# A change to a kernel

A Trainium2 kernel in Tile for eight cores. Each change is traced through the code before it is run; then its result is given, and at the end why.

## The inputs

From the reference program:

~~~python
kernel_name = 'mk_flamingo_gated_d1_seqx_r4_d8b72b'
~~~

The reference program's inputs, by name, type and shape, before any split over the cores:

~~~text
x: bfloat16 [8, 512, 256]
ctx_1024: bfloat16 [8, 1024, 256]
g_xattn: bfloat16 [1]
g_ffn: bfloat16 [1]
L0_xattn_cos: bfloat16 [1024, 32]
L0_xattn_sin: bfloat16 [1024, 32]
L0_xattn_ln_lat_g: bfloat16 [256]
L0_xattn_ln_lat_b: bfloat16 [256]
L0_xattn_ln_ctx_g: bfloat16 [256]
L0_xattn_ln_ctx_b: bfloat16 [256]
L0_xattn_Wq: bfloat16 [256, 1024]
L0_xattn_Wkv: bfloat16 [256, 2048]
L0_xattn_Wo: bfloat16 [1024, 256]
L0_xattn_bo: bfloat16 [256]
L0_ffn_router_w: bfloat16 [64, 256]
L0_ffn_correction_bias: bfloat16 [64]
L0_ffn_up_w: bfloat16 [64, 256, 128]
L0_ffn_down_w: bfloat16 [64, 128, 256]
L0_ffn_shared_up_w: bfloat16 [256, 512]
L0_ffn_shared_down_w: bfloat16 [512, 256]
~~~

## The kernel

This version passes the check below.

~~~python
from contextlib import ExitStack
import concourse.bass as bass
import concourse.tile as tile
from concourse import mybir
from concourse.masks import make_identity
F32 = mybir.dt.float32
BF = mybir.dt.bfloat16
ACT = mybir.ActivationFunctionType
ALU = mybir.AluOpType
AX = mybir.AxisListType
PSUM = bass.MemoryType.PSUM
DRAM = bass.MemoryType.DRAM
CLIP = 11.0
E_LO = 2.789468092868925e-10
R_MAX_BITS = 0x49742400
EPS = 1e-5
def input_shard_spec():
    b = ("core_a", "core_b", "hbm")
    return {"x": (b, None, None), "ctx_1024": (b, None, None)}
def run(tc, ins, outs, safe, fxp):
    nc = tc.nc
    V, S, G, T, SY = nc.vector, nc.scalar, nc.gpsimd, nc.tensor, nc.sync
    out = outs[0]
    def after(ins_, dep):
        tc.add_manual_dep(ins_.ins, dep.ins.name,
                          mybir.DependencyInfo(mybir.DependencyClass.Sync, mybir.DependencyReason.DATA),
                          reason="pace the load")
    es = ExitStack()
    con = es.enter_context(tc.tile_pool(name="con", bufs=1))
    pp = es.enter_context(tc.tile_pool(name="pp", bufs=2, space=PSUM))
    dr = es.enter_context(tc.tile_pool(name="dr", bufs=1, space=DRAM))
    eb = ExitStack()
    pb = eb.enter_context(tc.tile_pool(name="pb", bufs=1, side="right"))
    wb = eb.enter_context(tc.tile_pool(name="wb", bufs=2, side="right"))
    ea = ExitStack()
    pa = ea.enter_context(tc.tile_pool(name="pa", bufs=1))
    wa = ea.enter_context(tc.tile_pool(name="wa", bufs=2))
    idf = con.tile([128, 128], F32, name="idf")
    idb = con.tile([128, 128], BF, name="idb")
    make_identity(nc, idf[:])
    G.tensor_copy(idb[:], idf[:])
    mhalf = con.tile([128, 4], F32, name="mhalf")
    V.memset(mhalf[:], -0.5)
    warm = con.tile([128, 2], F32, name="warm")
    S.activation(warm[:], mhalf[:, 0:2], ACT.Exp)
    kT = pb.tile([128, 8, 1024], BF, name="kT")
    zw = kT[:, 0, 0:512]
    V.memset(zw, 0.0)
    sgn = con.tile([128, 1], F32, name="sgn")
    for r in range(4):
        V.memset(sgn[r * 32:(r + 1) * 32, :], -1.0 if r % 2 == 0 else 1.0)
    ctx = pa.tile([128, 8, 256], BF, name="ctx")
    x = pa.tile([128, 4, 256], BF, name="x")
    wkv = pa.tile([128, 2, 2048], BF, name="wkv")
    wq = pb.tile([128, 2, 1024], BF, name="wq")
    wo = con.tile([128, 8, 256], BF, name="wo")
    cs = pa.tile([128, 2, 8, 32], BF, name="cs")
    lnp = pa.tile([128, 4, 2], BF, name="lnp")
    gts = con.tile([128, 2], BF, name="gts")
    bo = pa.tile([128, 256], BF, name="bo")
    rw = con.tile([64, 256], BF, name="rw")
    cbias = con.tile([128, 64], BF, name="cbias")
    upw = con.tile([128, 64, 2, 128], BF, name="upw")
    dnw = con.tile([128, 64, 256], BF, name="dnw")
    suw = con.tile([128, 2, 512], BF, name="suw")
    sdw = con.tile([128, 4, 256], BF, name="sdw")
    cin = ins["ctx_1024"][0, :, :].rearrange("(p i) d -> p i d", i=8)
    for c in range(4):
        SY.dma_start(out=ctx[:, 2 * c:2 * c + 2, :], in_=cin[:, 2 * c:2 * c + 2, :])
    S.dma_start(out=cs[:, 0], in_=ins["L0_xattn_cos"][:, :].rearrange("(p i) d -> p i d", i=8))
    S.dma_start(out=cs[:, 1], in_=ins["L0_xattn_sin"][:, :].rearrange("(p i) d -> p i d", i=8))
    S.dma_start(out=x[:], in_=ins["x"][0, :, :].rearrange("(p i) d -> p i d", i=4))
    for j, nm in enumerate(("ln_ctx_g", "ln_ctx_b", "ln_lat_g", "ln_lat_b")):
        G.dma_start(out=lnp[:, j, :], in_=ins["L0_xattn_" + nm][:].rearrange("(p h) -> p h", h=2))
    wkvv = ins["L0_xattn_Wkv"][:, :].rearrange("(p h) c -> p h c", h=2)
    wqv = ins["L0_xattn_Wq"][:, :].rearrange("(p h) c -> p h c", h=2)
    SY.dma_start(out=wkv[:, :, 0:512], in_=wkvv[:, :, 0:512])
    SY.dma_start(out=wq[:, :, 0:512], in_=wqv[:, :, 0:512])
    SY.dma_start(out=wkv[:, :, 1024:1536], in_=wkvv[:, :, 1024:1536])
    SY.dma_start(out=wkv[:, :, 512:1024], in_=wkvv[:, :, 512:1024])
    SY.dma_start(out=wkv[:, :, 1536:2048], in_=wkvv[:, :, 1536:2048])
    SY.dma_start(out=wq[:, :, 512:1024], in_=wqv[:, :, 512:1024])
    SY.dma_start(out=gts[:, 0:1], in_=ins["g_xattn"][None, :].to_broadcast([128, 1]))
    SY.dma_start(out=gts[:, 1:2], in_=ins["g_ffn"][None, :].to_broadcast([128, 1]))
    SY.dma_start(out=bo[:], in_=ins["L0_xattn_bo"][None, :].to_broadcast([128, 256]))
    def late_loads():
        SY.dma_start(out=cbias[:], in_=ins["L0_ffn_correction_bias"][None, :].to_broadcast([128, 64]))
        SY.dma_start(out=rw[:], in_=ins["L0_ffn_router_w"][:, :])
        SY.dma_start(out=wo[:], in_=ins["L0_xattn_Wo"][:, :].rearrange("(k p) c -> p k c", p=128))
        SY.dma_start(out=suw[:], in_=ins["L0_ffn_shared_up_w"][:, :].rearrange("(p h) c -> p h c", h=2))
        SY.dma_start(out=sdw[:], in_=ins["L0_ffn_shared_down_w"][:, :].rearrange("(k p) c -> p k c", p=128))
    def load_experts(c, dep):
        e0 = c * 8
        a = G.dma_start(out=upw[:, e0:e0 + 8],
                        in_=ins["L0_ffn_up_w"][e0:e0 + 8].rearrange("e (p h) c -> p e h c", h=2))
        b = G.dma_start(out=dnw[:, e0:e0 + 8], in_=ins["L0_ffn_down_w"][e0:e0 + 8].rearrange("e p c -> p e c"))
        after(a, dep)
        after(b, dep)
    from concourse.mybir import EngineType as ET
    es.enter_context(tc.manual_schedule(engines={ET.PE, ET.Activation, ET.DVE}))
    def ln_stats(pool, src, tiles, nm):
        n = len(tiles)
        st = pool.tile([128, n, 6], F32, name=nm + "st")
        mv = pool.tile([128, n, 2], F32, name=nm + "mv")
        for k, i in enumerate(tiles):
            V.bn_stats(st[:, k, :], src[:, i, :])
        for k in range(n):
            V.bn_aggr(mv[:, k, :], st[:, k, :])
        return mv
    ln32 = pa.tile([128, 4, 2], F32, name="ln32")
    chat = pa.tile([128, 8, 256], BF, name="chat")
    ctxT = pa.tile([128, 2, 1024], BF, name="ctxT")
    latT = pb.tile([128, 2, 512], BF, name="latT")
    cs4 = pa.tile([128, 2, 8, 4, 32], BF, name="cs4")
    for c in range(2):
        S.copy(cs4[:, c], cs[:, c].unsqueeze(2).to_broadcast([128, 8, 4, 32]))
    csT = pa.tile([128, 2, 1024], BF, name="csT")
    def cs_half(c, half):
        pt = pp.tile([128, 512], BF, name="pt", tag="gen")
        for i in range(4):
            T.transpose(pt[:, i * 128:(i + 1) * 128], cs4[:, c, half * 4 + i].rearrange("p r d -> p (r d)"), idb[:])
        S.copy(csT[:, c, half * 512:(half + 1) * 512], pt[:])
    csp = {}
    def cs_tr(half):
        pt = csp[half] = pp.tile([128, 512], BF, name="ptc", tag="sc")
        for i in range(4):
            T.transpose(pt[:, i * 128:(i + 1) * 128], cs4[:, 1, half * 4 + i].rearrange("p r d -> p (r d)"), idb[:])
    def cs_ev(half):
        V.tensor_scalar(csT[:, 1, half * 512:(half + 1) * 512], csp[half][:], sgn[:, 0:1], None, ALU.mult)
    lst = {}
    def stats(q):
        mv = ln_stats(pa, ctx, (2 * q, 2 * q + 1), f"c{q}")
        ve = pa.tile([128, 2], F32, name=f"cve{q}")
        V.tensor_scalar(ve[:], mv[:, :, 1], EPS, None, ALU.add)
        rs = pa.tile([128, 2], F32, name=f"crs{q}")
        G.tensor_tensor(rs[:], ve[:], mhalf[:, 0:2], ALU.pow)
        lst[q] = (mv, rs)
    def hat(q):
        mv, rs = lst[q]
        for k in range(2):
            i = 2 * q + k
            V.tensor_scalar(chat[:, i, :], ctx[:, i, :], mv[:, k, 0:1], rs[:, k:k + 1], ALU.subtract, ALU.mult)
    def ctx_tr(q):
        pt = pp.tile([128, 2, 256], BF, name="pt", tag="gen")
        for h in range(2):
            for k in range(2):
                T.transpose(pt[:, h, k * 128:(k + 1) * 128], chat[:, 2 * q + k, h::2], idb[:])
        for h in range(2):
            S.activation(ctxT[:, h, q * 256:(q + 1) * 256], pt[:, h, :], ACT.Identity,
                         bias=ln32[:, 1, h:h + 1], scale=ln32[:, 0, h:h + 1])
    xst = {}
    def x_stats():
        mv = ln_stats(pa, x, range(4), "x")
        ve = pa.tile([128, 4], F32, name="xve")
        V.tensor_scalar(ve[:], mv[:, :, 1], 1.0 + EPS, EPS * EPS, ALU.mult, ALU.add)
        rs = pa.tile([128, 4], F32, name="xrs")
        G.tensor_tensor(rs[:], ve[:], mhalf[:], ALU.pow)
        xst[0] = (mv, rs)
    xhat = pa.tile([128, 4, 256], BF, name="xhat")
    def x_hat():
        mv, rs = xst[0]
        for i in range(4):
            V.tensor_scalar(xhat[:, i, :], x[:, i, :], mv[:, i, 0:1], rs[:, i:i + 1], ALU.subtract, ALU.mult)
    def lat_half(h):
        pt = pp.tile([128, 512], BF, name="ptl", tag="sc")
        for i in range(4):
            T.transpose(pt[:, i * 128:(i + 1) * 128], xhat[:, i, h::2], idb[:])
        if h == 0:
            S.activation(latT[:, h, :], pt[:], ACT.Identity, bias=ln32[:, 3, h:h + 1], scale=ln32[:, 2, h:h + 1])
        else:
            V.tensor_scalar(latT[:, h, :], pt[:], ln32[:, 2, h:h + 1], ln32[:, 3, h:h + 1], ALU.mult, ALU.add)
    th = con.tile([128, 2], F32, name="th")
    vv = pb.tile([128, 8, 16, 65], BF, name="vv")
    G.memset(vv[:, :, :, 64:65], 1.0)
    qT = pb.tile([128, 8, 512], BF, name="qT")
    attnT = [con.tile([128, 8, 256], BF, name=f"attnT{i}") for i in range(2)]
    po_, rot = {}, [0]
    def ptile(nm):
        rot[0] += 1
        if not po_ and rot[0] % 3 == 0:
            return pp.tile([128, 512], F32, name=nm, tag="y", bufs=1)
        return pp.tile([128, 512], F32, name=nm, tag="gen")
    def vpiece(c, st, act=False):
        pv = ptile("pv")
        for h in range(2):
            T.matmul(pv[:], ctxT[:, h, st * 128:(st + 1) * 128], wkv[:, h, 1024 + c * 512:1024 + (c + 1) * 512],
                     start=(h == 0), stop=(h == 1))
        dst = vv[:, st, c * 8:(c + 1) * 8, 0:64]
        s_ = pv[:].rearrange("p (a b) -> p a b", b=64)
        if act or st % 2 == 0:
            S.copy(dst, s_)
        else:
            V.tensor_copy(dst, s_)
    krs = {}
    def kpiece(p, c):
        if c == 0:
            krs[p] = wa.tile([128, 1024], BF, name="kr")
        kr = krs[p]
        pk = ptile("pk")
        for h in range(2):
            T.matmul(pk[:], wkv[:, h, p * 128:(p + 1) * 128], ctxT[:, h, c * 512:(c + 1) * 512],
                     start=(h == 0), stop=(h == 1))
        S.copy(kr[:, c * 512:(c + 1) * 512], pk[:])
        if c == 1:
            ks = wa.tile([128, 1024], BF, name="ks")
            krs[p] = (kr, ks)
            for b in range(4):
                o = b ^ 1
                (SY if b % 2 == 0 else G).dma_start(out=ks[b * 32:(b + 1) * 32, :], in_=kr[o * 32:(o + 1) * 32, :])
    def qpiece(p, hf):
        pq = ptile("pq") if hf == 0 else pp.tile([128, 512], F32, name="pq", tag="gen")
        n0 = hf * 256
        for h in range(2):
            T.matmul(pq[:, 0:256], wq[:, h, p * 128:(p + 1) * 128], latT[:, h, n0:n0 + 256], start=(h == 0), stop=(h == 1))
        V.tensor_copy(qT[:, p, n0:n0 + 256], pq[:, 0:256])
    def rope1(p):
        t1 = wa.tile([128, 1024], BF, name="t1")
        dep = V.tensor_tensor(t1[:], krs[p][0][:], csT[:, 0, :], ALU.mult)
        if p >= 3:
            load_experts(p - 3, dep)
        krs[p] = (t1, krs[p][1])
    def rope2(p):
        t1, ks = krs[p]
        t2 = wa.tile([128, 1024], BF, name="t2")
        V.tensor_tensor(t2[:], ks[:], csT[:, 1, :], ALU.mult)
        krs[p] = (t1, t2)
    def rope3(p):
        t1, t2 = krs.pop(p)
        V.tensor_tensor(kT[:, p, :], t1[:], t2[:], ALU.add)
    rcs = con.tile([128, 2, 8, 2, 2, 1], F32, name="rcs")
    sc_, pe_, pc_, av_, at_ = {}, {}, {}, {}, {}
    def dec(g):
        return g // 32, (g // 4) % 8, g % 4
    def qk(g):
        hf, p, u = dec(g)
        sc = pp.tile([128, 2, 2, 256], F32, name="sc", tag="sc")
        for s2 in range(2):
            st = 2 * u + s2
            for hh in range(2):
                a = hh * 64
                T.matmul(sc[:, hh, s2, :], kT[a:a + 64, p, st * 128:(st + 1) * 128],
                         qT[a:a + 64, p, hf * 256:hf * 256 + 256], start=True, stop=True)
        sc_[g] = sc
    def expo(g):
        sc = sc_.pop(g)
        pe = wb.tile([128, 2, 2, 256], BF, name="pe", bufs=3)
        S.activation(pe[:], sc[:], ACT.Exp, bias=-CLIP, scale=0.125)
        pe_[g] = pe
    def clip(g):
        pc = wb.tile([128, 2, 2, 256], BF, name="pc", bufs=4)
        V.tensor_scalar(pc[:], pe_.pop(g)[:], 1.0, E_LO, ALU.min, ALU.max)
        pc_[g] = pc
    def avm(g):
        hf, p, u = dec(g)
        if u == 0:
            av_[0] = pp.tile([128, 2, 2, 65], F32, name="av", tag="av", bufs=1)
        av, pc = av_[0], pc_.pop(g)
        for s2 in range(2):
            for hh in range(2):
                for nt in range(2):
                    T.matmul(av[:, hh, nt, :], pc[:, hh, s2, nt * 128:(nt + 1) * 128],
                             vv[:, 2 * u + s2, 2 * p + hh, :], start=(u + s2 + hh + nt == 0),
                             stop=(u == 3 and s2 == 1), skip_group_check=True)
        if u == 3:
            rc = rcs[:, hf, p]
            V.reciprocal(rc, av[:, :, :, 64:65])
            attn = wb.tile([128, 2, 2, 64], BF, name="attn")
            V.tensor_tensor(attn[:].rearrange("p n h d -> p h n d"), av[:, :, :, 0:64],
                            rc.to_broadcast([128, 2, 2, 64]), ALU.mult)
            at_[g] = attn
    def fin(g):
        hf, p, u = dec(g)
        attn = at_.pop(g)
        pt = pp.tile([128, 256], BF, name="pta", tag="gen")
        for nt in range(2):
            T.transpose(pt[:, nt * 128:(nt + 1) * 128], attn[:, nt].rearrange("p h d -> p (h d)"), idb[:])
        V.tensor_copy(attnT[hf][:, p, :], pt[:])
    def wo_acc(hf, p):
        if p == 0:
            po_[hf] = pp.tile([128, 2, 256], F32, name="po", tag="y", bufs=1)
        for nt in range(2):
            T.matmul(po_[hf][:, nt, :], attnT[hf][:, p, nt * 128:(nt + 1) * 128], wo[:, p, :],
                     start=(p + nt == 0), stop=(p == 7), skip_group_check=True)
    def exact(hf):
        for p in range(8):
            attn = wb.tile([128, 2, 2, 64], BF, name="attn")
            for hh in range(2):
                a = hh * 64
                for nt in range(2):
                    n0 = hf * 256 + nt * 128
                    sc = pp.tile([128, 2, 512], F32, name="sc", tag="sc")
                    for c in range(2):
                        T.matmul(sc[:, c, :], qT[a:a + 64, p, n0:n0 + 128], kT[a:a + 64, p, c * 512:(c + 1) * 512],
                                 start=True, stop=True)
                    sc1 = sc[:].rearrange("p a b -> p (a b)")
                    cl = wb.tile([128, 1024], F32, name="cl", bufs=1)
                    V.tensor_scalar(cl[:], sc1, 8.0 * CLIP, -8.0 * CLIP, ALU.min, ALU.max)
                    nm = wb.tile([128, 1], F32, name="nm")
                    V.tensor_reduce(nm[:], cl[:], AX.X, ALU.max)
                    V.tensor_scalar(nm[:], nm[:], -0.125, None, ALU.mult)
                    pe = wb.tile([128, 1024], BF, name="pe")
                    S.activation(pe[:], cl[:], ACT.Exp, bias=nm[:, 0:1], scale=0.125)
                    pt = pp.tile([128, 1024], BF, name="pt", tag="gen")
                    for st in range(8):
                        T.transpose(pt[:, st * 128:(st + 1) * 128], pe[:, st * 128:(st + 1) * 128], idb[:])
                    pc = wb.tile([128, 1024], BF, name="pc")
                    V.tensor_copy(pc[:], pt[:])
                    av = pp.tile([128, 65], F32, name="av", tag="av", bufs=1)
                    for st in range(8):
                        T.matmul(av[:], pc[:, st * 128:(st + 1) * 128], vv[:, st, 2 * p + hh, :],
                                 start=(st == 0), stop=(st == 7))
                    rr = wb.tile([128, 1], F32, name="rr")
                    V.reciprocal(rr[:], av[:, 64:65])
                    V.tensor_scalar(attn[:, nt, hh, :], av[:, 0:64], rr[:, 0:1], None, ALU.mult)
            at_[hf * 32 + p * 4] = attn
            fin(hf * 32 + p * 4)
            wo_acc(hf, p)
    def spin(n):
        pz = pp.tile([128, 512], F32, name="pz", tag="av", bufs=1)
        for _ in range(n):
            T.matmul(pz[:], zw[:, 0:128], zw, start=True, stop=True)
    spin(9)
    S.copy(ln32[:, 0:2], lnp[:, 0:2])
    stats(0)
    stats(1)
    hat(0)
    ctx_tr(0)
    cs_half(0, 0)
    spin(1)
    stats(2)
    hat(1)
    ctx_tr(1)
    cs_half(0, 1)
    stats(3)
    hat(2)
    cs_tr(0)
    ctx_tr(2)
    hat(3)
    cs_tr(1)
    ctx_tr(3)
    kpiece(0, 0)
    x_stats()
    S.copy(ln32[:, 2:4], lnp[:, 2:4])
    cs_ev(0)
    cs_ev(1)
    kpiece(0, 1)
    vpiece(0, 0, True)
    vpiece(0, 1, True)
    vpiece(0, 2, True)
    x_hat()
    rope1(0)
    lat_half(0)
    lat_half(1)
    kpiece(1, 0)
    rope2(0)
    qpiece(0, 0)
    kpiece(1, 1)
    rope3(0)
    vpiece(0, 3)
    late_loads()
    S.activation(th[:], gts[:], ACT.Tanh)
    xb = con.tile([128, 4, 256], F32, name="xb")
    def make_xb():
        tbo = pa.tile([128, 256], F32, name="tbo", tag="tbo")
        V.tensor_scalar(tbo[:], bo[:], th[:, 0:1], None, ALU.mult)
        dep = G.tensor_tensor(xb[:], x[:], tbo[:].unsqueeze(1).to_broadcast([128, 4, 256]), ALU.add)
        load_experts(6, dep)
        load_experts(7, dep)
    fills = {}
    def put(slot, *fs):
        fills.setdefault(slot, []).extend(fs)
    lates = {}
    def late(slot, *fs):
        lates.setdefault(slot, []).extend(fs)
    put(0, lambda: vpiece(0, 4))
    late(0, lambda: rope1(1))
    late(1, lambda: rope2(1))
    late(1, lambda: rope3(1))
    put(1, lambda: vpiece(0, 5), lambda: kpiece(2, 0))
    put(2, lambda: kpiece(2, 1), lambda: qpiece(1, 0))
    late(3, lambda: rope1(2))
    late(5, lambda: rope2(2))
    late(5, lambda: rope3(2))
    put(3, lambda: vpiece(0, 6))
    put(4, lambda: vpiece(0, 7))
    put(5, lambda: qpiece(2, 0))
    for p in range(3, 8):
        put(4 * p - 9, lambda p=p: kpiece(p, 0))
        put(4 * p - 8, lambda p=p: kpiece(p, 1))
        put(4 * p - 6, lambda p=p: qpiece(p, 0))
        late(6 if p == 3 else 4 * p - 7, lambda p=p: rope1(p))
        late(4 * p - 5, lambda p=p: rope2(p))
        late(4 * p - 5, lambda p=p: rope3(p))
    for i, s0 in enumerate((6, 9, 10, 13, 14, 17, 18, 21)):
        put(s0, lambda i=i: vpiece(1, i))
    for p in range(8):
        put(28 + 4 * p, lambda p=p: qpiece(p, 1))
    late(27, make_xb)
    rT = con.tile([128, 2, 64], F32, name="rT")
    rwf = pa.tile([64, 256], F32, name="rwf", tag="tbo")
    def make_rT():
        pt = pp.tile([128, 2, 64], F32, name="ptr", tag="gen")
        for h in range(2):
            T.transpose(pt[:, h, :], rwf[:, h::2], idf[0:64, 0:64])
        V.tensor_copy(rT[:], pt[:])
    late(24, lambda: load_experts(5, V.tensor_copy(rwf[:], rw[:])))
    put(26, make_rT)
    x1 = con.tile([128, 4, 256], F32, name="x1")
    xTb = [con.tile([128, 2, 256], BF, name=f"xTb{i}") for i in range(2)]
    cBs = {}
    def trans(hf, pool, pf):
        mv1 = pf.tile([128, 2, 2], F32, name=f"mv1{hf}")
        st1 = pf.tile([128, 2, 6], F32, name=f"st1{hf}")
        vt = pf.tile([128, 2], F32, name=f"vt{hf}")
        frs = pf.tile([128, 2], F32, name=f"frs{hf}")
        def x1_(nt):
            V.scalar_tensor_tensor(x1[:, 2 * hf + nt, :], po_[hf][:, nt, :], th[:, 0:1], xb[:, 2 * hf + nt, :],
                                   ALU.mult, ALU.add)
        def bn_(nt):
            V.bn_stats(st1[:, nt, :], x1[:, 2 * hf + nt, :])
        x1_(0)
        yield
        x1_(1)
        yield
        bn_(0)
        yield
        bn_(1)
        V.bn_aggr(mv1[:, 0, :], st1[:, 0, :])
        V.bn_aggr(mv1[:, 1, :], st1[:, 1, :])
        V.tensor_scalar(vt[:], mv1[:, :, 1], EPS, None, ALU.add)
        G.tensor_tensor(frs[:], vt[:], mhalf[:, 0:2], ALU.pow)
        yield
        yield
        xn = pf.tile([128, 2, 256], F32, name="xn", tag="xn")
        for i in range(2):
            V.tensor_scalar(xn[:, i, :], x1[:, 2 * hf + i, :], mv1[:, i, 0:1], frs[:, i:i + 1],
                            ALU.subtract, ALU.mult)
            yield
        xTf = pf.tile([128, 2, 256], F32, name="xTf", tag="xTf")
        pt = pp.tile([128, 2, 256], F32, name="ptf", tag="gen")
        for h in range(2):
            for i in range(2):
                T.transpose(pt[:, h, i * 128:(i + 1) * 128], xn[:, i, h::2], idf[:])
        yield
        for h in range(2):
            V.tensor_copy(xTf[:, h], pt[:, h])
            yield
        G.tensor_copy(xTb[hf][:], xTf[:])
        plg = pp.tile([128, 2, 64], F32, name="plg", tag="gen")
        for i in range(2):
            for h in range(2):
                T.matmul(plg[:, i, :], xTf[:, h, i * 128:(i + 1) * 128], rT[:, h, :], start=(h == 0), stop=(h == 1))
        tl = lambda n, *sh, dt=F32: pf.tile([128, *sh], dt, name=n, tag="r_" + n)
        sco = tl("sco", 2, 64)
        S.activation(sco[:], plg[:], ACT.Exp, scale=-1.0)
        yield
        sfc = tl("sfc", 2, 64)
        V.tensor_scalar(sco[:], sco[:], 1.0, None, ALU.add)
        yield
        V.reciprocal(sco[:, 0, :], sco[:, 0, :])
        yield
        V.reciprocal(sco[:, 1, :], sco[:, 1, :])
        G.tensor_tensor(sfc[:], sco[:], cbias[:].unsqueeze(1).to_broadcast([128, 2, 64]), ALU.add)
        yield
        a = sfc[:].rearrange("p i (g e) -> p (i g) e", e=8)
        t8 = tl("t8", 16, 8)
        for k in range(16):
            V.max(t8[:, k, :], a[:, k, :])
            if k % 4 == 3:
                yield
        gs = tl("gs", 2, 8)
        V.tensor_tensor(gs[:].rearrange("p i g -> p (i g)"), t8[:, :, 0], t8[:, :, 1], ALU.add)
        g8 = tl("g8", 2, 8)
        for i in range(2):
            V.max(g8[:, i, :], gs[:, i, :])
        gm = tl("gm", 2, 8)
        V.tensor_tensor(gm[:], gs[:], g8[:, :, 3:4].to_broadcast([128, 2, 8]), ALU.is_ge)
        yield
        msk = tl("msk", 2, 64)
        V.tensor_tensor(msk[:].rearrange("p i (g e) -> p (i g) e", e=8), a,
                        gm[:].rearrange("p i g -> p (i g)").unsqueeze(2).to_broadcast([128, 16, 8]), ALU.mult)
        m8, rp = tl("m8", 2, 8), tl("rep", 2, 64)
        for i in range(2):
            V.max(m8[:, i, :], msk[:, i, :])
        yield
        for i in range(2):
            V.match_replace(rp[:, i, :], m8[:, i, :], msk[:, i, :], -1e30)
        w = tl("w", 2, 64)
        V.tensor_tensor(w[:], rp[:], msk[:], ALU.is_lt)
        yield
        V.tensor_tensor(w[:], w[:], sco[:], ALU.mult)
        ws = tl("ws", 2)
        V.tensor_reduce(ws[:], w[:], AX.X, ALU.add)
        yield
        V.tensor_scalar(ws[:], ws[:], 1e-20, 0.4, ALU.add, ALU.mult)
        wr = tl("wr", 2, 1)
        V.reciprocal(wr[:, :, 0], ws[:])
        cmb = tl("cmb", 2, 64, dt=BF)
        V.tensor_tensor(cmb[:], w[:], wr[:].to_broadcast([128, 2, 64]), ALU.mult)
        yield
        yield
        pc = pp.tile([64, 256], BF, name="pcT", tag="gen")
        for i in range(2):
            T.transpose(pc[:, i * 128:(i + 1) * 128], cmb[:, i, :], idb[:])
        yield
        cT = con.tile([64, 256], BF, name="cT")
        V.tensor_copy(cT[:], pc[:])
        cd = dr.tile([64, 256], BF, name=f"cd{hf}")
        SY.dma_start(out=cd[:], in_=cT[:])
        cB = pool.tile([128, 64, 256], BF, name=f"cB{hf}")
        cBs[hf] = cB
        e0 = 0
        for n in (2, 2, 4, 8, 8, 8, 8, 8, 8, 8):
            SY.dma_start(out=cB[:, e0:e0 + n, :], in_=cd[e0:e0 + n, :].unsqueeze(0).to_broadcast([128, n, 256]))
            e0 += n
    NE = 68
    pools = {}
    class Ffn:
        def __init__(self, t0, nt, steps, ytag, lag):
            self.t0, self.nt, self.blocks, self.lag = t0, nt, steps, lag
            self.y, self.ytag = None, ytag
            self.j = 0
            self.hs, self.qs = {}, {}
        def up(self, j):
            bl, tag, pool = self.blocks[j]
            work = pools[pool]
            n, hf, N = len(bl), self.t0 // 2, self.nt * 128
            n0 = (self.t0 % 2) * 128
            sc = pp.tile([128, n, N], F32, name="u", tag=tag)
            for k, b in enumerate(bl):
                for h in range(2):
                    wt = suw[:, h, b * 128:(b + 1) * 128] if b < 4 else upw[:, b - 4, h, :]
                    T.matmul(sc[:, k, :], wt, xTb[hf][:, h, n0:n0 + N], start=(h == 0), stop=(h == 1))
            r = work.tile([128, n, N], BF, name="r")
            S.activation(r[:], sc[:], ACT.Relu)
            if bl[-1] < 4:
                hh = work.tile([128, n, N], BF, name="hh")
                if pool == "f":
                    S.activation(hh[:], r[:], ACT.Square)
                else:
                    V.tensor_tensor(hh[:], r[:], r[:], ALU.mult)
                self.hs[j] = hh
            else:
                q = work.tile([128, n, N], BF, name="q")
                if hf == 0 and pool == "f" and j % 2:
                    S.activation(q[:], r[:], ACT.Square)
                else:
                    V.tensor_tensor(q[:], r[:], r[:], ALU.mult)
                self.qs[j] = q
        def mul(self, j):
            if j not in self.qs:
                return
            bl, tag, pool = self.blocks[j]
            n, hf, N = len(bl), self.t0 // 2, self.nt * 128
            n0 = (self.t0 % 2) * 128
            hh = pools[pool].tile([128, n, N], BF, name="hh")
            V.tensor_tensor(hh[:], self.qs.pop(j)[:], cBs[hf][:, bl[0] - 4:bl[0] - 4 + n, n0:n0 + N], ALU.mult)
            self.hs[j] = hh
        def down(self, j):
            hh = self.hs.pop(j)
            if self.y is None:
                self.y = pp.tile([128, self.nt, 256], F32, name=f"y{self.t0}", tag=self.ytag, bufs=1)
            for k, b in enumerate(self.blocks[j][0]):
                wt = sdw[:, b, :] if b < 4 else dnw[:, b - 4, :]
                for i in range(self.nt):
                    T.matmul(self.y[:, i, :], hh[:, k, i * 128:(i + 1) * 128], wt,
                             start=(b == 0 and i == 0), stop=(b == NE - 1), skip_group_check=True)
        def step(self):
            nj = len(self.blocks)
            j = self.j
            if j >= nj + self.lag:
                return False
            if self.lag > 1 and 1 <= j <= nj:
                self.mul(j - 1)
            if j < nj:
                self.up(j)
            if self.lag == 1 and j < nj:
                self.mul(j)
            if j >= self.lag:
                self.down(j - self.lag)
            self.j += 1
            return True
        def finish(self, flag=False):
            while self.step():
                pass
            t0, nt = self.t0, self.nt
            n = nt * 256
            yo = con.tile([128, n + (2 if flag else 0)], BF, name=f"yo{t0}")
            V.scalar_tensor_tensor(yo[:, 0:n], self.y[:].rearrange("p a b -> p (a b)"), th[:, 1:2],
                                   x1[:, t0:t0 + nt, :].rearrange("p a b -> p (a b)"), ALU.mult, ALU.add)
            if flag:
                V.tensor_reduce(yo[:, n:n + 2], rcs[:].rearrange("p a b c d o -> p a (b c d o)"), AX.X, ALU.max)
            return yo
    def emit(t0, nt, yo):
        n = nt * 256
        w = yo.shape[1]
        ev = pg.tile([128, 8, w], BF, name=f"ev{t0}", tag=f"ev{nt}")
        with tc.collective(replica_groups=[list(range(8))], shared_outs=[ev[:]], sems=1) as cc:
            (recv,) = cc.sems
            inc = cc.remote_dma_broadcast_einops(ev[:], yo[:], remote_sem=recv, repeat="R p f -> S p R f")
            cc.wait_inc(recv, inc, acquire=[ev[:]])
        SY.dma_start(out=out[:, :, :].rearrange("r (p i) d -> p r (i d)", i=4)[:, :, t0 * 256:t0 * 256 + n],
                     in_=ev[:, :, 0:n])
        return ev
    def close():
        eg.close()
        ef.close()
        es.close()
    if safe:
        for s in sorted(set(fills) | set(lates)):
            for f in fills.get(s, []) + lates.get(s, []):
                f()
        ea.close()
        ef = ExitStack()
        pf = ef.enter_context(tc.tile_pool(name="pf", bufs=1, reuse_waits="tile"))
        wf = ef.enter_context(tc.tile_pool(name="wf", bufs=3, reuse_waits="tile"))
        exact(0)
        for _ in trans(0, pf, pf):
            pass
        exact(1)
        eb.close()
        eg = ExitStack()
        pg = eg.enter_context(tc.tile_pool(name="pg", bufs=1, side="right", reuse_waits="tile"))
        wg = eg.enter_context(tc.tile_pool(name="wg", bufs=3, side="right", reuse_waits="tile"))
        pools["g"] = wg
        for _ in trans(1, pg, pf):
            pass
        for t0 in (0, 2):
            f = Ffn(t0, 2, [(list(range(b, b + 4)), "sc", "g") for b in range(0, NE, 4)], "y", 1)
            emit(t0, 2, f.finish())
        close()
        return None
    LAG = 4
    st = {}
    fA = Ffn(0, 2, [([2 * j, 2 * j + 1], "sc", "f") for j in range(34)], "av", 2)
    for g in range(64):
        if g == 34:
            ea.close()
            ef = ExitStack()
            pf = ef.enter_context(tc.tile_pool(name="pf", bufs=1, reuse_waits="tile"))
            wf = ef.enter_context(tc.tile_pool(name="wf", bufs=3, reuse_waits="tile"))
            pools["f"] = wf
            st["t"] = trans(0, pf, pf)
        if g % 2 == 0:
            qk(g)
            qk(g + 1)
        expo(g)
        for f in fills.get(g, ()):
            f()
        if g >= 1:
            clip(g - 1)
        if g % 4 == 1 and g >= 9:
            fin(g - 6)
        if g >= LAG:
            avm(g - LAG)
        if g % 4 == 2 and g >= 10:
            wo_acc(*dec(g - 7)[0:2])
        for f in lates.get(g, ()):
            f()
        if g >= 39:
            next(st["t"], None)
    next(st["t"], None)
    clip(63)
    fA.up(0)
    fA.up(1)
    avm(60)
    fin(59)
    avm(61)
    avm(62)
    avm(63)
    wo_acc(1, 6)
    fA.up(2)
    fin(63)
    fA.down(0)
    wo_acc(1, 7)
    fA.j = 3
    eb.close()
    eg = ExitStack()
    pg = eg.enter_context(tc.tile_pool(name="pg", bufs=1, side="right", reuse_waits="tile"))
    wg = eg.enter_context(tc.tile_pool(name="wg", bufs=3, side="right", reuse_waits="tile"))
    pools["g"] = wg
    for _ in trans(1, pg, pf):
        fA.step()
    bl = [[0, 1, 2, 3]] + [list(range(b, b + 8)) for b in range(4, 60, 8)] + [[60, 61, 62, 63], [64, 65], [66, 67]]
    tags = ["sc"] * 9 + ["gen"] * 2
    f2 = Ffn(2, 1, [(b, "sc", "g") for b in bl[:-3] + [list(range(60, 68))]], "y", 2)
    f3 = Ffn(3, 1, [(b, t, "g") for b, t in zip(bl, tags)], "av", 2)
    def handoff(fa, fb):
        while fa.j < len(fa.blocks):
            fa.step()
        for _ in range(2):
            fa.step()
            fb.mul(fb.j - 1)
            fb.up(fb.j)
            fb.j += 1
    handoff(fA, f2)
    f2.step()
    f2.step()
    evA = emit(0, 2, fA.finish(flag=True))
    handoff(f2, f3)
    f3.step()
    f3.step()
    emit(2, 1, f2.finish())
    fm = con.tile([128, 1], F32, name="fm")
    V.tensor_reduce(fm[:], evA[:, :, 512:514], AX.XY, ALU.max)
    for _ in range(2):
        f3.step()
    pt = pp.tile([1, 128], F32, name="ptg", tag="gen")
    T.transpose(pt[:], fm[:], idf[:])
    f3.step()
    fx = fxp.tile([1, 1], F32, name="fx")
    V.tensor_reduce(fx[:], pt[:], AX.X, ALU.max)
    while f3.j < 9:
        f3.step()
    f3.mul(8)
    f3.up(9)
    f3.up(10)
    f3.mul(9)
    f3.down(7)
    f3.mul(10)
    f3.down(8)
    f3.down(9)
    f3.down(10)
    f3.j = 13
    emit(3, 1, f3.finish())
    close()
    return fx
def kernel(tc, ins, outs):
    nc = tc.nc
    with tc.tile_pool(name="fxp", bufs=1) as fxp:
        fx = run(tc, ins, outs, False, fxp)
        rv = nc.values_load(fx[:].bitcast(mybir.dt.int32), skip_runtime_bounds_check_because="only compared")
        with tc.If(rv >= R_MAX_BITS):
            run(tc, ins, outs, True, fxp)
~~~

## The check

Each version is built for the chip and then run in the instruction-level simulator with its race detector on. The run must end, and the outputs must be finite and agree with the reference within bounds. A version can fail by a data race, a semaphore race, a deadlock, NaN or inf, wrong values, a read of memory that it has not written, or a refusal by the build. The simulator fills memory that was never written with NaN and refuses most reads of bytes that still belong to an earlier tile. Tile gives a tile its slot at its first write; tiles of one tag take their slots in the order in which the code first writes them, while other ready work may be reordered; a deadlock over slots is found when the kernel is built.

## Change 1, to the kernel above

~~~diff
--- before.py
+++ after.py
@@ -149,26 +149,27 @@
             S.activation(ctxT[:, h, q * 256:(q + 1) * 256], pt[:, h, :], ACT.Identity,
                          bias=ln32[:, 1, h:h + 1], scale=ln32[:, 0, h:h + 1])
     xst = {}
-    def x_stats():
-        mv = ln_stats(pa, x, range(4), "x")
-        ve = pa.tile([128, 4], F32, name="xve")
+    def x_stats(q):
+        mv = ln_stats(pa, x, (2 * q, 2 * q + 1), f"x{q}")
+        ve = pa.tile([128, 2], F32, name=f"xve{q}")
         V.tensor_scalar(ve[:], mv[:, :, 1], 1.0 + EPS, EPS * EPS, ALU.mult, ALU.add)
-        rs = pa.tile([128, 4], F32, name="xrs")
-        G.tensor_tensor(rs[:], ve[:], mhalf[:], ALU.pow)
-        xst[0] = (mv, rs)
+        rs = pa.tile([128, 2], F32, name=f"xrs{q}")
+        G.tensor_tensor(rs[:], ve[:], mhalf[:, 0:2], ALU.pow)
+        xst[q] = (mv, rs)
     xhat = pa.tile([128, 4, 256], BF, name="xhat")
-    def x_hat():
-        mv, rs = xst[0]
-        for i in range(4):
-            V.tensor_scalar(xhat[:, i, :], x[:, i, :], mv[:, i, 0:1], rs[:, i:i + 1], ALU.subtract, ALU.mult)
-    def lat_half(h):
-        pt = pp.tile([128, 512], BF, name="ptl", tag="sc")
-        for i in range(4):
-            T.transpose(pt[:, i * 128:(i + 1) * 128], xhat[:, i, h::2], idb[:])
-        if h == 0:
-            S.activation(latT[:, h, :], pt[:], ACT.Identity, bias=ln32[:, 3, h:h + 1], scale=ln32[:, 2, h:h + 1])
-        else:
-            V.tensor_scalar(latT[:, h, :], pt[:], ln32[:, 2, h:h + 1], ln32[:, 3, h:h + 1], ALU.mult, ALU.add)
+    def x_hat(q):
+        mv, rs = xst[q]
+        for k in range(2):
+            i = 2 * q + k
+            V.tensor_scalar(xhat[:, i, :], x[:, i, :], mv[:, k, 0:1], rs[:, k:k + 1], ALU.subtract, ALU.mult)
+    def x_tr(q, tag):
+        pt = pp.tile([128, 2, 256], BF, name="ptl", tag=tag)
+        for h in range(2):
+            for k in range(2):
+                T.transpose(pt[:, h, k * 128:(k + 1) * 128], xhat[:, 2 * q + k, h::2], idb[:])
+        n0 = q * 256
+        S.activation(latT[:, 0, n0:n0 + 256], pt[:, 0, :], ACT.Identity, bias=ln32[:, 3, 0:1], scale=ln32[:, 2, 0:1])
+        V.tensor_scalar(latT[:, 1, n0:n0 + 256], pt[:, 1, :], ln32[:, 2, 1:2], ln32[:, 3, 1:2], ALU.mult, ALU.add)
     th = con.tile([128, 2], F32, name="th")
     vv = pb.tile([128, 8, 16, 65], BF, name="vv")
     G.memset(vv[:, :, :, 64:65], 1.0)
@@ -227,6 +228,13 @@
     def rope3(p):
         t1, t2 = krs.pop(p)
         V.tensor_tensor(kT[:, p, :], t1[:], t2[:], ALU.add)
+    def rope_first():
+        t1, ks = krs.pop(0)
+        t2 = wa.tile([128, 1024], BF, name="t2")
+        for c in range(2):
+            sl = slice(c * 512, (c + 1) * 512)
+            V.tensor_tensor(t2[:, sl], ks[:, sl], csT[:, 1, sl], ALU.mult)
+            V.tensor_tensor(kT[:, 0, sl], t1[:, sl], t2[:, sl], ALU.add)
     rcs = con.tile([128, 2, 8, 2, 2, 1], F32, name="rcs")
     sc_, pe_, pc_, av_, at_ = {}, {}, {}, {}, {}
     def dec(g):
@@ -339,23 +347,21 @@
     cs_tr(1)
     ctx_tr(3)
     kpiece(0, 0)
-    x_stats()
+    x_stats(0)
     S.copy(ln32[:, 2:4], lnp[:, 2:4])
     cs_ev(0)
     cs_ev(1)
     kpiece(0, 1)
+    x_hat(0)
+    x_tr(0, "sc")
     vpiece(0, 0, True)
     vpiece(0, 1, True)
+    rope1(0)
+    qpiece(0, 0)
     vpiece(0, 2, True)
-    x_hat()
-    rope1(0)
-    lat_half(0)
-    lat_half(1)
     kpiece(1, 0)
-    rope2(0)
-    qpiece(0, 0)
     kpiece(1, 1)
-    rope3(0)
+    rope_first()
     vpiece(0, 3)
     late_loads()
     S.activation(th[:], gts[:], ACT.Tanh)
@@ -403,8 +409,11 @@
         for h in range(2):
             T.transpose(pt[:, h, :], rwf[:, h::2], idf[0:64, 0:64])
         V.tensor_copy(rT[:], pt[:])
-    late(24, lambda: load_experts(5, V.tensor_copy(rwf[:], rw[:])))
-    put(26, make_rT)
+    late(25, lambda: load_experts(5, V.tensor_copy(rwf[:], rw[:])))
+    put(27, make_rT)
+    late(22, lambda: x_stats(1))
+    late(24, lambda: x_hat(1))
+    put(26, lambda: x_tr(1, "gen"))
     x1 = con.tile([128, 4, 256], F32, name="x1")
     xTb = [con.tile([128, 2, 256], BF, name=f"xTb{i}") for i in range(2)]
     cBs = {}
~~~

### Trace

1. The hunks in order.
 - `x_stats(q)`, `x_hat(q)`: the latent statistics split into two pairs of tiles. New pa names are `x0st`, `x1st`, `x0mv`, `x1mv`, `xve0/1`, `xrs0/1`; `xst` is keyed by q.
 - `lat_half(h)` becomes `x_tr(q, tag)`: one PSUM tile [128,2,256] BF, evacuated by ACT (h=0) and DVE (h=1) into `latT[:, h, q*256:+256]`.
 - `rope_first()`: pair 0's second product and sum, in two 512-column halves.
 - Prologue: q=0 calls only; `qpiece(0, 0)` and `rope1(0)` move earlier, `rope_first` replaces `rope2(0)`/`rope3(0)`.
 - Slots: `rwf` copy with `load_experts(5)` moves from late 24 to late 25, `make_rT` from put 26 to put 27. New are late 22 `x_stats(1)`, late 24 `x_hat(1)`, put 26 `x_tr(1, "gen")`.

2. Statistics shapes. With q=1, `ln_stats(pa, x, (2, 3), "x1")` gives st [128,2,6] and mv [128,2,2]. `mv[:, :, 1]` is [128,2] and matches `ve` and `mhalf[:, 0:2]`. `x_hat(1)` runs k=0,1 to i=2,3 with `mv[:, k, 0:1]` and `rs[:, k:k + 1]`. All indices are in range, and the variance constants `1.0 + EPS, EPS * EPS` are kept. The names meet no other in pa (`c0st`.. and `xhat` differ; `x1` is in con). The pow on `G` has SBUF operands only, so it is legal.

3. Does anything read the second half of `latT` before slot 26? `qpiece(p, 0)` has n0=0 and reads `latT[:, h, 0:256]`, which `x_tr(0, "sc")` writes earlier in the prologue. `qpiece(p, 1)` reads 256:512 and is put at 28+4p: 28, 32, ..., 56. `x_tr(1, "gen")` at 26 writes 256:512 for both h. The chain is 22, 24, 26, 28, strictly increasing. `qk(32)` then reads `qT[..., 0, 256:512]` from slot 28, and `qk(60)` reads p=7 from slot 56. Closed.

4. Transpose layout: for h, k, `pt[:, h, k * 128:(k + 1) * 128]` takes `xhat[:, 2 * q + k, h::2]`. Target column n0+k*128 equals (2q+k)*128, the column that `i * 128` gave before. Bias and scale stay `ln32[:, 3, h]` and `ln32[:, 2, h]`, and `S.copy(ln32[:, 2:4], ...)` stands before `x_tr(0)`. Values agree.

5. PSUM: `pt` is 2*256*2 = 1024 bytes, in one bank, and now ACT reads `pt[:, 0, :]` while DVE reads `pt[:, 1, :]` of that bank. Formerly each half had its own tile. By the Trainium skill's PSUM page, two engines on one bank and quadrant collide even read against read. Is there an order? Tile serializes any same-bank pair of two engines within a tensor, and `manual_schedule` fixes instruction order, with no critical section that would take the waits away. The DVE read thus waits for the ACT read. No cycle arises: the ACT instruction needs only the transposes and `ln32`, both earlier. Closed by that serialization. Its price is time only.

6. Transposed 2-byte writes: each block is 128 contiguous elements starting at a multiple of 256 bytes, so every pair is an aligned word, the case the same page calls right. Nothing accumulates in that tile.

7. Slots of "sc" (2 buffers, 4096 bytes each): cs_tr(0), cs_tr(1), then `x_tr(0)`, then qk. `cs_ev(0)` and `cs_ev(1)` stand before `x_tr(0)` on DVE and free the slots. `x_tr(0)` frees its slot before `qk(1)` needs it. "gen" at 26: `fin(19)` used it at 25 and evacuated on DVE there; at 26 `x_tr(1)` is evacuated by its own ACT and DVE lines; at 27 `make_rT` follows. Each tile's last reader is emitted before the tile that reuses its slot, on engines held to written order. No slot deadlock.

8. `ptile` rotation by hand: kpiece(0,0)=1, kpiece(0,1)=2, vpiece(0,0)=3 on "y", vpiece(0,1)=4, qpiece(0,0)=5, vpiece(0,2)=6 on "y", kpiece(1,0)=7, kpiece(1,1)=8, vpiece(0,3)=9 on "y". Each "y" tile is read whole by its own copy before the next. The number of calls up to 9 is unchanged, so later rotation is too.

9. `rope_first`: `kpiece(0, 1)` sets `krs[0] = (kr, ks)`, `rope1(0)` makes it `(t1, ks)`, and the pop at `rope_first` gets those. c=0 handles 0:512 and c=1 handles 512:1024 of `t2` and `kT[:, 0]`. `csT[:, 0]` comes from the two `cs_half` calls, `csT[:, 1]` from both `cs_ev` calls, all earlier. The `kT[:, 0, 0:512]` bytes also serve as `zw`; both `spin` calls precede in written order, and the write after read is tracked. `krs[1]` is untouched. `t1`, `t2` keep their names and 2 slots.

10. Tag "tbo" (1 buffer): `rwf` is first written at late 25, read by `make_rT` in fills of 27, and `tbo` is first written by `make_xb` in lates of 27. Fills run before lates in the fast loop and in `fills.get(s, []) + lates.get(s, [])`. So the slot frees first. `rT` is needed only by `trans`, from g=39 on.

11. GpSimd: could `load_experts(5)` block the pow of `x_stats(1)`? The DMA depends on the DVE copy at 25, behind `x_hat(1)` at 24, which needs the pow. A scheduler that takes only ready instructions places the pow first, so there is no cycle. Pow at 22 needs only `ve`.

12. Lifetimes: `x`, `xhat` and the new small tiles live in pa, closed at g=34; the last uses are 26 and 27. `latT` is in pb and stays. The safe path sorts slots and gives 22, 24, 25, 26, 27, 28, the same order.

13. SBUF space before g=34, tiles padded to 32 bytes per partition. con: 97120 (upw and dnw 65536, attnT 8192, wo 4096, suw and sdw 4096, xb and x1 8192, xTb 2048, yo 2080, the rest 2880). pb: 16384+4096+2048+16640+8192 = 47360. wb: 6144+8192+1024 = 15360. wa: 8*2048 = 16384. pa: 36032 without the x statistics, whose tiles grow from 96+32+32+32 = 192 to 2*(64+32+32+32) = 320, so 36352. With fxp 32 the sum is 212608 against about 212,800: about 200 bytes are left. The growth is at most 128 bytes. Constants the builder itself may keep are not printed, so a small doubt stays, but the printed tiles fit.

14. Weighing: data order, indices, slots and lifetimes all close. The riskiest new access is the pair of ACT and DVE reads of one bank in `x_tr`, closed by Tile's same-bank serialization. The narrow SBUF margin is the remaining doubt, and would show as a build refusal. The forecast is that the version passes.

Verdict before the run: it passes the check (chance of passing: 86 in 100).

### Result

The version passed the check.

## Why change 1 passed

A near version deadlocked:

~~~text
concourse.bass_interp.DeadlockException: Deadlock detected!
Tile tbo_1112 (needed by I-1113, InstTensorScalarPtr from kernel.py::371) is waiting for a slot of tag 'tbo' (without tag= or offset=, a tile's tag is its name) of pool 'pa' (bufs=1); all of that tag's slots are held by rwf_384.
Tile pe_1172 (needed by I-1173, InstActivation from kernel.py::255) is waiting for a slot of tag 'pe' (without tag= or offset=, a tile's tag is its name) of pool 'wb' (bufs=3); all of that tag's slots are held by pe_1097, pe_1129, pe_1146.
[cut]
~~~

From that version to this one:

~~~diff
--- before.py
+++ after.py
@@ -411,5 +411,5 @@
         V.tensor_copy(rT[:], pt[:])
     late(25, lambda: load_experts(5, V.tensor_copy(rwf[:], rw[:])))
-    put(30, make_rT)
+    put(27, make_rT)
     late(22, lambda: x_stats(1))
     late(24, lambda: x_hat(1))
~~~

The tightest place is tag `tbo` of pool `pa`, with one slot (`bufs=1`). `rwf` is written by `late(25, ...)`. Its last readers are the transposes in `make_rT`, and `make_xb` then writes `tbo` into the same slot from `late(27, make_xb)`. `put(27, make_rT)` keeps this right: the loop runs a slot's `fills` before its `lates`, so the readers of `rwf` are issued before the `tbo` write, on engines held to written order by `tc.manual_schedule`.

The near version had `put(30, make_rT)`. Its message says that `tbo_1112` waits for the slot held by `rwf_384`. On DVE the blocked `tbo` write stands in front of `clip(27)` and later work. `expo(30)` therefore finds all three `pe` buffers held, which fits the message's second line.

The rest of the circle is likely, since the message is cut. `ptr` needs a `gen` slot, but both belong to `pq` of slot 28 and `pta` of `fin(23)`. Their DVE copies stand behind the `tbo` write.

The deciding rule comes from the check's statement and the message: a tile takes its slot at first write, and one slot must be released first. The other new orders also hold: `x_tr(1, "gen")` at 26 precedes `qpiece(0, 1)` at 28, and Tile serializes the two engines' reads of `ptl`'s bank.

The trace in hindsight. The forecast was right. Step 10 decided it: `rwf` written at late 25, read in the fills of 27, `tbo` written in the lates of 27. The near run confirms that this order carries the kernel.



Recounted: 212608 bytes against about 212,800 leaves about 200, and the statistics grow from 192 to 320. Step 13's doubt over builder constants that are not printed is settled by the build. Step 11 rested on a guess about how the scheduler places GpSimd work; the pass shows no deadlock there. Step 10 did not follow what a later `make_rT` would block. Step 5's bank order rests on Tile's serialization, and no chip run is shown.

To carry over. When work is moved between numbered slots on engines held to written order, check for each one-slot tag that the old tile's last reader is issued before the next tile's first write, counting fills before lates within a slot.
